# A change to a kernel

A Trainium2 kernel in Tile. Each change is traced through the code before it is run; then its result is given, and at the end why.

## The inputs

From the reference program:

~~~python
kernel_name = 'mk_conv_preact_d1_conv_nchw256_8b64b0'
def setup_inputs(seed: int = 0):
    np.random.seed(seed)
    _w = jnp.asarray
    def _rec_inputs():
        import jax
        import jax.numpy as jnp
        _gk = jax.random.key(seed)
        x = 7.22e-05 + 1 * jax.random.normal(jax.random.fold_in(_gk, 1), (32, 256, 32, 32), jnp.float32)
        return x
    x = _rec_inputs()
    def _L0_conv_setup():
        import jax, jax.numpy as jnp
        import numpy as np
        N_HEADS = 8
        EMBED_C = 256
        OUT_C = 256
        MASK_CENTER = True
        def _to_multihead(t):
            B, C, S = t.shape
            return jnp.transpose(t.reshape(B, N_HEADS, C // N_HEADS, S), (0, 1, 3, 2))
        key = jax.random.key(seed)
        ks = jax.random.split(key, 5)
        B, C, H, W = (32, 256, 32, 32)
        x = jax.random.normal(ks[0], (B, C, H, W), dtype=jnp.float32)
        s = 1.0 / np.sqrt(C)
        q_w = jax.random.normal(ks[1], (EMBED_C, C), dtype=jnp.float32) * s
        q_b = jax.random.normal(ks[2], (EMBED_C,), dtype=jnp.float32) * s
        kv_w = jax.random.normal(ks[3], (EMBED_C + OUT_C, C), dtype=jnp.float32) * s
        kv_b = jax.random.normal(ks[4], (EMBED_C + OUT_C,), dtype=jnp.float32) * s
        return {'x': x, 'q_w': q_w, 'q_b': q_b, 'kv_w': kv_w, 'kv_b': kv_b}
    _L0_conv_all = _L0_conv_setup()
    _L0_conv_in = {k: v for k, v in _L0_conv_all.items() if k in ('q_w', 'q_b', 'kv_w', 'kv_b', )}
    del _L0_conv_all
    return {
        "x": x,
        "L0_conv_q_w": _L0_conv_in["q_w"],
        "L0_conv_q_b": _L0_conv_in["q_b"],
        "L0_conv_kv_w": _L0_conv_in["kv_w"],
        "L0_conv_kv_b": _L0_conv_in["kv_b"],
    }
~~~

## The kernel

This version passes the check below. Parts that the changes do not touch are left out, as marked.

~~~python
import math
from contextlib import ExitStack
import concourse.bass as bass
import concourse.tile as tile
from concourse import mybir
from concourse.masks import make_identity
from concourse._compat import with_exitstack
F32 = mybir.dt.float32
I32 = mybir.dt.int32
AF = mybir.ActivationFunctionType
ALU = mybir.AluOpType
AX = mybir.AxisListType
ENG = mybir.EngineType
PSUM = bass.MemoryType.PSUM
P = 128
HD = 32
CPG = 8
HALF = 512
MASKED = -10000.0
LOWEST = -1.0e30
# ... lines 21 to 23 left out
SHORT = 3 * P
ROW = 64
KEYS = 64
# ... lines 27 to 36 left out
):
    nc = tc.nc
    B, C, H, W = x.shape
    S = H * W
    NG = C // P
    NB = S // P
    NH = S // HALF
    BPH = HALF // P
    SCALE = 1.0 / math.sqrt(HD)
    const = ctx.enter_context(tc.tile_pool(name="const", bufs=1))
# ... lines 47 to 54 left out
    pick = const.tile([P, HD], F32, name="pick")
# ... lines 56 to 58 left out
    nc.gpsimd.affine_select(
        out=avg, in_=avg, pattern=[[-CPG, P // CPG], [0, CPG]],
        compare_op=ALU.is_ge, fill=0.0, base=0, channel_multiplier=1,
    )
    nc.gpsimd.affine_select(
        out=avg, in_=avg, pattern=[[CPG, P // CPG], [0, CPG]],
        compare_op=ALU.is_ge, fill=0.0, base=CPG - 1, channel_multiplier=-1,
# ... lines 66 to 69 left out
    inv_last = const.tile([P, 4, HALF // HD], F32, name="inv_last")
    place = const.tile([P, 1], mybir.dt.uint32, name="place")
    nc.gpsimd.iota(place, pattern=[[0, 1]], base=0, channel_multiplier=1)
# ... lines 73 to 76 left out
    wT = const.tile([P, NG, 3 * C], F32, name="wT")
    qk_bias = const.tile([P, 2, NG], F32, name="qk_bias")
    v_bias_col = const.tile([P, NG], F32, name="v_bias_col")
    def unshifted():
        live = {}
# ... lines 82 to 84 left out
        xpool = tc.alloc_tile_pool(name="xpool", bufs=4)
        def load_part(b, g, cols):
            if (g, cols.start) == (0, 0):
                live["x", b] = xpool.tile([P, NG, S], F32, tag="x", name=f"x_{b}")
            nc.sync.dma_start(out=live["x", b][:, g, cols], in_=x_in[b, :, g, cols])
        def load(b):
            width = S if b else HALF
            for g in range(NG):
                for at in range(0, S, width):
                    load_part(b, g, slice(at, at + width))
        load(0)
        work = tc.alloc_tile_pool(name="work", bufs=2)
        qkpool = tc.alloc_tile_pool(name="qkpool", bufs=2)
        epool = tc.alloc_tile_pool(name="epool", bufs=3)
        small = tc.alloc_tile_pool(name="small", bufs=2)
        dram = tc.alloc_tile_pool(name="dram", bufs=2, space=bass.MemoryType.DRAM)
        ps_s = tc.alloc_tile_pool(name="ps_s", bufs=2, space=PSUM)
        ps_t = tc.alloc_tile_pool(name="ps_t", bufs=1, space=PSUM)
        ps_o = tc.alloc_tile_pool(name="ps_o", bufs=1, space=PSUM)
        pools = [xpool, work, qkpool, epool, small, dram, ps_s, ps_t, ps_o]
        def lone(name):
            return ps_o.tile([P, HALF], F32, tag="acc", name=name)
        def room(name):
            at = live.pop("room", None)
            if at is None:
                at = ps_s.tile([P, 2, HALF], F32, tag="sT", name=name)
                live["room"] = at
                return at[:, 0, :]
            return at[:, 1, :]
        def load_weights(junk):
# ... lines 115 to 118 left out
            for n, w in enumerate((q_w, kv_w[0:C], kv_w[C : 2 * C])):
                live["wn", n] = epool.tile([P, 4, SHORT], F32, tag=f"eh{n}", bufs=1, name=f"wn_{n}")[:, :NG, :C]
                nc.sync.dma_start(out=live["wn", n], in_=w.rearrange("(o p) c -> p o c", p=P))
            nc.sync.dma_start(out=qk_bias[:, 0, :], in_=q_b.rearrange("(g p) -> p g", p=P))
            nc.sync.dma_start(out=qk_bias[:, 1, :], in_=kv_b[0:C].rearrange("(g p) -> p g", p=P))
            nc.sync.dma_start(out=v_bias_col, in_=kv_b[C : 2 * C].rearrange("(g p) -> p g", p=P))
        def turn_weights(n):
            wn = live["wn", n]
            pt = ps_s.tile([P, 2, HALF], F32, tag="sT", name=f"wt_{n}")
            for cc in range(NG):
                for o in range(NG):
                    nc.tensor.transpose(pt[:, cc, o * P : (o + 1) * P], wn[:, o, cc * P : (cc + 1) * P], ident)
            nc.scalar.copy(wT[:, :, n * C : (n + 1) * C], pt[:, :, :C])
        def keep_busy(n, width=P):
# ... lines 133 to 147 stand in the diff
        def norm_channels(b, g):
            if g == 0:
                live["mv", b] = small.tile([P, NG, 2], F32, tag="mv", name=f"mv_{b}")
                live["st", b] = small.tile([P, NG, NH * 6], F32, tag="st", bufs=1, name=f"st_{b}")
            st = live["st", b][:, g, :].rearrange("p (c s) -> p c s", c=NH)
            def one(c):
                nc.vector.bn_stats(st[:, c, :], live["x", b][:, g, c * HALF : (c + 1) * HALF])
            steps = [lambda c=c: one(c) for c in range(NH)]
            if b == 0:
                steps.append(lambda: nc.vector.bn_aggr(live["mv", b][:, g, :], st))
            return steps
# ... lines 159 to 170 left out
        def norm_groups(b):
# ... lines 172 to 174 left out
            return [lambda g=g: nc.vector.bn_aggr(mv[:, g, :], live["eight", b][:, :, g, :]) for g in range(NG)] + [
                lambda: nc.vector.tensor_scalar(mean, mv[:, :, 0], -1.0, None, ALU.mult),
                lambda: nc.vector.tensor_scalar(rstd, mv[:, :, 1], 1e-5, None, ALU.add),
            ]
        def norm_mean(b):
            mv = live["mv", b]
            pm = lone(f"pm_{b}")
            product(pm[:, :NG], avg, mv[:, :, 0])
            live["dev", b] = small.tile([P, NG], F32, tag="dev", bufs=1, name=f"dev_{b}")
# ... lines 184 to 191 left out
        def norm_variance(b):
            pv = lone(f"pv_{b}")
            product(pv[:, :NG], avg, live.pop(("dev", b)))
# ... lines 195 to 204 left out
        def norm_apply(b, hf, g, which=(0, 1)):
            if (g, which[0]) == (0, 0):
                live["xn", b, hf] = work.tile([P, NG, HALF], F32, tag="xn", bufs=2, name=f"xn_{b}_{hf}")
            xn, xt = live["xn", b, hf][:, g, :], live["x", b][:, g, hf * HALF : (hf + 1) * HALF]
            rstd = live["rstd", b][:, g : g + 1]
            for s in which:
                to, of = blocks(xn, s), blocks(xt, s, s == 1)
                if (b, hf, s) == (0, 0, 1):
                    nc.scalar.activation(to, live["less_mean"][:, g], AF.Identity, scale=rstd)
                elif b == 0:
                    nc.vector.tensor_scalar(to, of, live["minus_mean", b][:, g : g + 1], rstd, ALU.add, ALU.mult)
                else:
                    nc.scalar.activation(to, of, AF.Identity, bias=live["shift", b][:, g : g + 1], scale=rstd)
        def project_qk(b, g, n, hf, bank=room):
            key = ("qk"[n], b, g)
            if hf == 0:
                live[key] = qkpool.tile([P, S], F32, tag="qk"[n], name=f"{'qk'[n]}_{b}_{g}")
# ... lines 222 to 231 stand in the diff
            if (g, n, hf) == (1, 1, 0):
                nc.scalar.sem_inc(copied, 1)
        def project_v(b, n, bank=room):
# ... lines 235 to 246 stand in the diff
            def qk(n, g, hf, *bank):
                return lambda: project_qk(b, g, n, hf, *bank)
            def v(n, *bank):
                return lambda: project_v(b, n, *bank)
            early = [lone] if b == 0 else []
            return [
                qk(0, 0, 0, *early), qk(1, 0, 0), qk(0, 0, 1, *early), v(0, *early), qk(1, 0, 1), qk(0, 1, 0, lone),
# ... lines 254 to 279 stand in the diff
            order, waits = [], 0
            for word in VISITS[i][4].split():
                if word == "W":
                    order.append(waits)
# ... lines 284 to 290 stand in the diff
                if isinstance(op, int) or op[2] is None:
                    continue
                later = [
                    m for m in range(n + 1, len(order))
                    if not isinstance(order[m], int) and order[m][2] == op[2] and order[m][0] != op[0]
                ]
                if later:
                    met = [k for k in order[n : later[0]] if isinstance(k, int)]
                    raised[met[-1], op[:2]] = n
            begin = order.index(0)
            ends = {n: k for (k, _), n in raised.items()}
            for n, k in ends.items():
                order_of = [m for m, x in enumerate(order) if x == k and isinstance(x, int)]
# ... lines 304 to 337 stand in the diff
            banks = [ps_s.tile([P, 2, HALF], F32, tag="sT", name=f"sT_{name}_{a}") for a in range(2)]
            tri = ps_t.tile([P, 3 * HALF], F32, tag="tri", name=f"tri_{name}")
            long_of = {j: banks[a][:, n, :] for a in range(2) for n, j in enumerate(heads[a])}
            first, rest = [], []
            for n, op in enumerate(order):
                if isinstance(op, int):
                    live["free", op] = live.get(("free", op), 0) + list(ends.values()).count(op)
                    wait = nc.tensor.wait_ge(bank_free[op], live["free", op])
                    for ins in first:
                        tc.declare_no_dep(wait.ins, ins.ins, reason="the semaphore orders them")
# ... lines 348 to 351 left out
                if op[2] is not None:
                    if n < begin:
                        tc.no_tile_sem_insts.add(ins.ins.name)
                        first.append(ins)
                    else:
                        rest.append(ins)
            for lo in rest:
                for ins in first:
                    tc.declare_no_dep(lo.ins, ins.ins, reason="the semaphore orders them")
            for a in range(2):
                step = heads[a][1] - heads[a][0]
                nc.scalar.activation(e[:, heads[a][0] : heads[a][1] + 1 : step, :], banks[a], AF.Exp)
            if v == N - 3:
                nc.scalar.sem_inc(begun, 1)
            exp = nc.scalar.activation(
                eh[:, :, :wide], tri.rearrange("p (j q) -> p j q", q=SHORT)[:, :, :wide], AF.Exp
            )
            for ins in first:
                tc.add_to_no_dep_group(f"first_{name}", ins.ins)
                tc.add_to_no_dep_group("first", ins.ins)
            tc.declare_no_dep(exp.ins, group=f"first_{name}", reason="through the last products")
            tc.declare_fence(exp.ins, group=f"first_{name}")
            live["e", b, g, "L", i], live["e", b, g, "H", i] = e, eh
            mask(b, g, i)
        def tile_of(b, g, at):
            kind, i, cols = at
            return live["e", b, g, kind, i][:, :, cols]
        def values(b, v, part):
            g, i = divmod(v, len(VISITS))
            hf, *parts = PRODUCTS[i]
            total = sum(map(len, parts))
            for n, (at, kb, of) in enumerate(parts[part], part * len(parts[0])):
                first, last = FIRST[hf] == i and n == 0, LAST[hf] == i and n == total - 1
                if first:
                    live["acc"] = lone(f"acc_{b}_{g}_{hf}")
                acc, e = live["acc"], tile_of(b, g, at)
                for j in range(4):
                    h = 4 * g + j
                    nc.tensor.matmul(
                        acc[HD * j : HD * (j + 1), of], lhsT=live["v", b][:, kb, h * HD : (h + 1) * HD],
                        rhs=e[:, j, :], start=first, stop=last, skip_group_check=True,
                    )
            if part and LAST[hf] == i:
                if (b, g, hf) == (B - 1, NG - 1, NH - 1):
                    live["num", b, NH * g + hf] = acc
                else:
                    num = work.tile([P, HALF], F32, tag="num", bufs=8, name=f"num_{b}_{g}_{hf}")
                    nc.scalar.copy(num, acc)
                    live["num", b, NH * g + hf] = num
        def add_keys(b, v):
            g, i = divmod(v, len(VISITS))
            def one(to, at):
                to = tile_of(b, g, to)
                nc.vector.tensor_add(to, to, tile_of(b, g, at))
            hf = PRODUCTS[i][0]
            if LAST[hf] == i:
                live["sum", b, g, hf] = live["e", b, g, "L", hf]
            return [lambda pair=pair: one(*pair) for pair in ADDS[i]]
        def in_turn(chains):
            chains = [list(c) for c in chains]
            while any(chains):
# ... lines 413 to 415 left out
        def fold(b, n, rows):
            total = live["sum", b, *divmod(n, NH)]
            if (n, rows) == (1, HD):
                nc.gpsimd.drain()
            if (n, rows) == (1, 2 * HD):
                nc.gpsimd.wait_ge(begun, b + 1)
            if (n, rows) == (3, 2 * HD):
                nc.gpsimd.wait_ge(copied, b + 2)
            nc.gpsimd.dma_start(out=total[:rows], in_=total[rows : 2 * rows], accum_op=ALU.add)
        def stack(b, n):
            if n == 0:
                live["folded", b] = work.tile([P, 4, HALF], F32, tag="folded", bufs=1, name=f"folded_{b}")
            total = live.pop(("sum", b, *divmod(n, NH)))
            nc.sync.dma_start(out=live["folded", b][n * HD : (n + 1) * HD], in_=total[:HD])
        def sum_folded(b, heads):
            if heads.start == 0:
                live["rows", b] = small.tile([P, ROW], F32, tag="rows", name=f"rows_{b}")
            def turn(j):
                live["turned", j] = small.tile([P, HALF], F32, tag="turned", name=f"turned_{b}_{j}")
                nc.vector.transpose(live["turned", j], live["folded", b][:, j, :])
            def reduce(j):
                nc.vector.tensor_reduce(
                    live["rows", b][:, j * HALF // HD : (j + 1) * HALF // HD],
                    live.pop(("turned", j)).rearrange("p (k r) -> p k r", r=HD), AX.X, ALU.add,
                )
            return [lambda j=j, f=f: f(j) for f in (turn, reduce) for j in heads]
        def sum_keys(pd, e, of, start=True, stop=True):
            for j in range(4):
                nc.tensor.matmul(
                    pd[HD * j : HD * (j + 1), of], lhsT=pick, rhs=e[:, j, :],
                    start=start, stop=stop, skip_group_check=True,
                )
        def sums(n, parts, more=True):
# ... lines 449 to 451 left out
            for k, (at, of) in enumerate(parts):
                sum_keys(
                    live["pd", n], tile_of(B - 1, n // NH, at), of, start and k == 0, k == len(parts) - 1 and not more
# ... lines 455 to 457 left out
            elif not more:
                live["den", n] = small.tile([P, HALF], F32, tag="den", bufs=2, name=f"den_{n}")
                nc.scalar.copy(live["den", n], live["pd", n])
        def check(b):
            rows = live["rows", b]
            def both():
                nc.vector.scalar_tensor_tensor(in_range, rows, SUM_MIN, in_range, ALU.is_ge, ALU.mult)
                nc.vector.scalar_tensor_tensor(in_range, rows, SUM_MAX, in_range, ALU.is_le, ALU.mult)
            return [both]
        def invert(b, between=lambda: None):
            rows = live["rows", b]
# ... lines 469 to 471 left out
            nc.vector.reciprocal(inv, rows)
# ... lines 473 to 476 left out
            nc.sync.dma_start(
                out=spread.rearrange("a n j (m c) -> (n j m) a c", c=HD), in_=turned.rearrange("p (a c) -> p a c", a=2),
            )
        def with_scores(ahead=0):
            v = live["visit"]
            more = [n for i in range(v + 1, v + 1 + ahead) for n in PROGRAMS[i % len(VISITS)][1].values()]
            nc.sync.wait_ge(bank_free[0], live["free", 0] + more.count(0))
        def spread_inverses(b, h):
            if h == 0:
                live["rb", b] = work.tile([P, 4, HALF], F32, tag="rb", bufs=1, name=f"rb_{b}")
            nc.sync.dma_start(
                out=live["rb", b][h * HD : (h + 1) * HD],
                in_=live["spread", b][h // 2, :, h % 2, :].unsqueeze(0).broadcast_to([HD, 4, HALF]),
            )
        def invert_here(b, n, within=slice(0, HALF)):
            if ("rb", b) not in live:
                live["rb", b] = work.tile([P, 4, HALF], F32, tag="folded", bufs=1, name="rb_last")
            k = (within.stop - within.start) // HD
            turned = small.tile([P, HALF], F32, tag="turned", name=f"turned_{b}_{n}_{within.start}")[:, : k * HD]
            inv = inv_last[:, n, within.start // HD : within.stop // HD]
            return [
                lambda: nc.vector.transpose(turned, live["den", n][:, within]),
                lambda: nc.vector.reciprocal(inv, turned.rearrange("p (k r) -> p k r", r=HD)[:, :, 0]),
                lambda: nc.vector.transpose(
                    live["rb", b][:, n, within].rearrange("p (k r) -> p k r", r=HD),
                    inv.unsqueeze(2).broadcast_to([P, k, HD]),
                ),
            ]
        def finish(b, n, within=slice(0, HALF), later=None, queue=nc.sync):
            g, hf = divmod(n, NH)
# ... lines 507 to 519 stand in the diff
                if later is None:
# ... lines 521 to 530 stand in the diff
            last = inv_last.rearrange("p n k -> p (n k)")
            bounds = [small.tile([P, ROW], F32, tag=tag, name=f"{tag}_last") for tag in ("rows", "inv")]
            nc.gpsimd.tensor_scalar(bounds[0], last, 1.0 / SUM_MAX, None, ALU.is_ge)
            nc.gpsimd.tensor_scalar(bounds[1], last, 1.0 / SUM_MIN, None, ALU.is_le)
            pc = room("pc")
            for n, part in enumerate([in_range] + bounds):
                nc.tensor.matmul(pc[0:1, :ROW], lhsT=ones, rhs=part, start=n == 0, stop=n == 2)
            count = const.tile([1, 1], F32, name="count")
            nc.scalar.activation(pc[0:1, :ROW], pc[0:1, :ROW], AF.Identity, accum_out=count)
            inside = const.tile([1, 1], I32, name="inside")
            nc.scalar.copy(inside, count)
# ... lines 542 to 579 stand in the diff
        FIRST, LAST = (0, 2), (1, 4)
# ... lines 581 to 593 stand in the diff
                (("L", 1, Q(2, 4)), ("D", 3, Q(0, 2))),
# ... lines 595 to 605 stand in the diff
        def when(i, f, where=at):
            where.setdefault(i, []).append(f)
        def prepare(b, whens):
            for n, f in zip(whens, [
                lambda: norm_channels(b, 0), lambda: norm_channels(b, 1), lambda: norm_gather(b), lambda: norm_spread(b),
                lambda: norm_groups(b), lambda: norm_rstd(b),
            ] + [lambda hf=hf, g=g: norm_apply(b, hf, g) for hf, g in ((0, 0), (0, 1), (1, 0))]
              + [lambda s=s: norm_apply(b, 1, 1, (s,)) for s in range(2)]):
                if n is None:
                    in_turn([f() or []])
                elif isinstance(n, tuple):
                    n[1].setdefault(n[0], []).insert(len(beside.get(n[0], ())) if n[1] is beside else 0, f)
                else:
                    when(n, f, after)
        def between():
            for chain in live["chains"]:
                if chain:
                    chain.pop(0)()
                    return
        PROJECT = (-5, -4, -2, -3, 0, 1, 1, -1, 2, 4, 3, 6)
        PREPARE = (-13, -12, -10, -10, -9, -8, -7, -6, -4, -4, -3)
        SUMS = (4, 6, 8, 11)
        STACK = (6, 9, 11, 14)
        LOAD = 5
        SPREAD = (1, 1, 3, 4)
        FINISH = (N + 11, N + 11, N + 12, N + 13)
        every = range(4)
        ALIGN = 52, 0, 16
        with tc.manual_schedule(engines={ENG.PE, ENG.Activation, ENG.DVE, ENG.Pool, ENG.SP}):
            junk = small.tile([P, 1], F32, tag="most", name="junk")
            nc.scalar.activation(junk, ones, AF.Exp)
            load_weights(junk)
            for _ in range(ALIGN[0]):
                nc.vector.drain()
            for _ in range(ALIGN[1]):
                nc.gpsimd.wait_ge(live["arrived"], 1)
            keep_busy(56, HD)
# ... lines 643 to 645 left out
            keep_busy(6, HD)
            odd = work.tile([P, 4, HALF], F32, tag="folded", bufs=1, name="less_mean")[:, 0, :]
            live["less_mean"] = odd.rearrange("p (g n t) -> p g n t", g=NG, t=P)
            for g in range(NG):
                nc.scalar.activation(
                    live["less_mean"][:, g], blocks(live["x", 0][:, g, :HALF], 1, True), AF.Identity,
# ... lines 652 to 657 left out
            for _ in range(ALIGN[2]):
                nc.sync.drain()
            norm_deviation(0)
            norm_variance(0)
            turn_weights(0)
            norm_rstd(0)
            for hf in range(NH):
                for g in range(NG):
                    norm_apply(0, hf, g)
                if hf == 0:
                    turn_weights(1)
                    keep_busy(1)
                    turn_weights(2)
                    nc.vector.tensor_scalar_mul(qk_bias[:, 0, :], qk_bias[:, 0, :], SCALE)
            units = projections(0)
            for n, f in zip((None, None, 0, None, 0, 1, 1, 1) + PROJECT[8:], units):
                if n is None:
                    f()
                else:
                    when(n, f)
            if B > 1:
                prepare(1, (None, None, None, None, (1, beside), 2, 3, 4, 6, 6, 7))
            for b in range(B):
                first, last = b * N, b == B - 1
                if b >= 1:
                    for n, f in zip(PROJECT, projections(b)):
                        when(first + n, f)
                if b >= 2:
                    for n in range(NG * NH):
                        cols = slice(n % NH * HALF, (n % NH + 1) * HALF)
                        v = max(first - 2 * N + LOAD, 0)
                        if n % NH == 0:
                            when(v, lambda n=n: with_scores(n // NH))
                        when(v, lambda b=b, n=n, cols=cols: load_part(b, n // NH, cols))
                    prepare(b, [
                        (first + n, {5: at}.get(k, beside)) if k in (0, 1, 4, 5) else first + n for k, n in enumerate(PREPARE)
                    ])
                if not last:
                    for n in every:
                        v = first + SUMS[n]
                        when(v, lambda b=b, n=n: fold(b, n, 2 * HD), at if n == 0 else after)
                        when(v + 1, lambda b=b, n=n: fold(b, n, HD), after)
                        when(first + STACK[n], lambda b=b, n=n: stack(b, n), at if n else after)
                    late = b == B - 2
                    v = first + N + (4 if late else 5)
                    when(v, lambda b=b: sum_folded(b, every[:2]), beside)
                    when(v + 1, lambda b=b: sum_folded(b, every[2:]), beside)
# ... lines 705 to 710 left out
                    if not late:
                        when(first + FINISH[0], lambda b=b: check(b), beside)
                    for n in every:
                        v = first + (N + 8 + n // 2 if late else FINISH[n])
                        later = None if late else lambda send, first=first, v=v, n=n: when(*((first + 2 * N + 3, send) if n < 2 else (v + 1, send, after)))
                        when(v, lambda b=b, n=n, later=later: finish(b, n, later=later), beside)
                else:
                    when(first + 4, lambda: sums(0, WHOLE_OF[:1], False), after)
                    when(first + 7, lambda: sums(1, WHOLE_OF[1:2], False))
                    when(first + 8, lambda: sums(2, WHOLE_OF[2:3] + FIRST_ROWS, False))
                    for n, v in enumerate((6, 7, 8)):
                        when(first + v, lambda b=b, n=n: in_turn([invert_here(b, n)]), after)
                        when(first + v, lambda b=b, n=n: in_turn([finish(b, n)]), after)
            for i in range(B * N + 1):
                live["visit"] = i
                live.pop("room", None)
                if i < B * N:
                    scores(*divmod(i, N))
                b, v = divmod(i - 1, N)
                if i == B * N:
                    sums(3, FOURTH, False)
                live["chains"] = [f() for f in beside.pop(i, ())]
                if i:
                    values(b, v, 0)
                for f in at.pop(i, ()):
# ... lines 736 to 740 left out
                if i == B * N - 1:
                    sums(3, WHOLE_OF[3:] + SECOND + THIRD)
                for f in after.pop(i, ()):
                    f()
            assert not at and not after and not beside
# ... lines 746 to 748 left out
        for ins in nc.cur_bb.bb.instructions:
            if "TilePoolBoundary op=release" in ins.concise():
                tc.declare_no_dep(ins, group="first", reason="exponentials behind them are waited for")
        return inside
    def shifted():
        with ExitStack() as inner:
            pool = inner.enter_context(tc.tile_pool(name="g_pool", bufs=1))
            ps = inner.enter_context(tc.tile_pool(name="g_ps", bufs=1, space=PSUM))
            v_bias = pool.tile([P, C], F32, name="v_bias")
            nc.sync.dma_start(out=v_bias, in_=kv_b[C : 2 * C].rearrange("(o c) -> o c", o=1).broadcast_to([P, C]))
# ... lines 759 to 761 left out
            nc.gpsimd.iota(hidden_i, pattern=[[-P, NB]], base=S, channel_multiplier=-1)
# ... lines 763 to 766 left out
            nc.gpsimd.affine_select(
                out=mask, in_=mask, pattern=[[-1, 2 * S]],
                compare_op=ALU.is_gt, fill=LOWEST, base=S, channel_multiplier=1,
# ... lines 770 to 772 left out
            nc.gpsimd.affine_select(
                out=head_rows, in_=head_rows, pattern=[[-HD, 4]],
                compare_op=ALU.is_ge, fill=0.0, base=0, channel_multiplier=1,
            )
            nc.gpsimd.affine_select(
                out=head_rows, in_=head_rows, pattern=[[HD, 4]],
                compare_op=ALU.is_ge, fill=0.0, base=HD - 1, channel_multiplier=-1,
# ... lines 780 to 782 left out
            for j in range(4):
                nc.gpsimd.memset(head_cols[:, j * (P + HD) : j * (P + HD) + HD], 1.0)
            with tc.For_i(0, B, 1) as b:
                xt = pool.tile([P, NG, S], F32, name="g_x")
                nc.sync.dma_start(out=xt, in_=x_in[bass.ds(b, 1)].rearrange("o p g s -> p (o g) s"))
                mv = pool.tile([P, NG, 2], F32, name="g_mv")
                for g in range(NG):
                    st = pool.tile([P, NH, 6], F32, name="g_st")
                    for c in range(NH):
                        nc.vector.bn_stats(st[:, c, :], xt[:, g, c * HALF : (c + 1) * HALF])
                    nc.vector.bn_aggr(mv[:, g, :], st)
                pp = ps.tile([P, HALF], F32, name="g_pp")
                nc.tensor.matmul(pp[:, :NG], lhsT=avg, rhs=mv[:, :, 0], start=True, stop=True)
                mean = pool.tile([P, NG], F32, name="g_mean")
                nc.scalar.activation(mean, pp[:, :NG], AF.Identity, scale=-1.0)
                dev = pool.tile([P, NG], F32, name="g_dev")
                nc.gpsimd.tensor_tensor(dev, mv[:, :, 0], mean, ALU.add)
# ... lines 800 to 805 left out
                xn = pool.tile([P, NG, S], F32, name="g_xn")
# ... lines 807 to 821 left out
                with tc.For_i(0, NG, 1) as g:
                    qk = pool.tile([P, 2 * S], F32, name="g_qk")
                    for n in range(2):
                        nc.gpsimd.tensor_copy(still, wT[:, :, bass.ds(n * C + g * P, P)])
                        for hf in range(NH):
                            for cc in range(NG):
                                nc.tensor.matmul(
                                    pp, lhsT=still[:, cc, :], rhs=xn[:, cc, hf * HALF : (hf + 1) * HALF],
# ... lines 830 to 837 left out
                    with tc.For_i(0, NB, 1) as i, tc.For_i(0, 4, 1) as j:
# ... lines 839 to 873 left out
                        cols = bass.ds(g * S + i * P, P)
# ... lines 875 to 886 left out
def kernel(**inputs):
# ... lines 888 to 894 left out
    for name in _INS:
        a = _np.ascontiguousarray(inputs[name])
        arrays[f"in_{name}_dram"] = a
        args.append(nc.dram_tensor(f"in_{name}_dram", a.shape, _mybir.dt.from_np(a.dtype), kind="ExternalInput").ap())
    shape = inputs["x"].shape
    args.append(nc.dram_tensor("out_0_dram", shape, _mybir.dt.float32, kind="ExternalOutput").ap())
# ... lines 901 to 904 left out
~~~

## The check

Each version is built for the chip and then run in the instruction-level simulator with its race detector on. The run must end, and the outputs must be finite and agree with the reference within bounds. A version can fail by a data race, a semaphore race, a deadlock, NaN or inf, wrong values, a read of memory that it has not written, or a refusal by the build. The simulator fills memory that was never written with NaN and refuses most reads of bytes that still belong to an earlier tile. Tile gives a tile its slot at its first write; tiles of one tag take their slots in the order in which the code first writes them, while other ready work may be reordered; a deadlock over slots is found when the kernel is built.

## Change 1, to the kernel above

~~~diff
--- before.py
+++ after.py
@@ -133,15 +133,12 @@
             pt = ps_s.tile([P, 2, HALF], F32, tag="sT", name="busy")
             for _ in range(n):
                 nc.tensor.matmul(pt[:width, 0, :width], lhsT=ident[:, :width], rhs=ident[:, :width], start=True, stop=True)
-        def product(out, lhsT, rhs, start=True, stop=True, more=1):
+        def product(out, lhsT, rhs, start=True, stop=True):
             for c in range(P // HD):
-                part, n = slice(HD * c, HD * (c + 1)), more if c == 0 else 1
-                width = rhs.shape[-1] // n
-                for k in range(n):
-                    cols = slice(k * width, (k + 1) * width)
-                    nc.tensor.matmul(
-                        out[part, cols], lhsT=lhsT[:, part], rhs=rhs[:, cols], start=start, stop=stop, skip_group_check=True
-                    )
+                part = slice(HD * c, HD * (c + 1))
+                nc.tensor.matmul(
+                    out[part], lhsT=lhsT[:, part], rhs=rhs, start=start, stop=stop, skip_group_check=True
+                )
         def blocks(tokens, s, turned=False):
             of = tokens.rearrange("p (n t) -> p n t", t=P)[:, s::2, :]
             return of[:, :, ::-1] if turned else of
@@ -222,10 +219,12 @@
             cols = slice(hf * HALF, (hf + 1) * HALF)
             pp = bank(f"pp_{b}_{g}_{n}_{hf}")
             for cc in range(NG):
-                product(
-                    pp, wT[:, cc, n * C + g * P : n * C + (g + 1) * P], live["xn", b, hf][:, cc, :],
-                    start=cc == 0, stop=cc == NG - 1, more=2 if (g, n, cc) == (0, 0, NG - 1) else 1,
-                )
+                of = live["xn", b, hf][:, cc, :]
+                for s in range(2):
+                    product(
+                        blocks(pp, s), wT[:, cc, n * C + g * P : n * C + (g + 1) * P], blocks(of, s, n == 0 and s == 1),
+                        start=cc == 0, stop=cc == NG - 1,
+                    )
             nc.scalar.activation(
                 live[key][:, cols], pp, AF.Identity, bias=qk_bias[:, n, g : g + 1], scale=(SCALE, 1.0)[n],
             )
@@ -235,12 +234,12 @@
             if n == 0:
                 live["v", b] = work.tile([P, NB, C], F32, tag="v", name=f"v_{b}")
             pp = bank(f"ppv_{b}_{n}").rearrange("p (s c) -> p s c", c=C)
-            hf, at = divmod(2 * n * P, HALF)
+            hf, at = divmod(2 * n, BPH)
             for s in range(2):
-                tokens = slice(at + s * P, at + (s + 1) * P)
                 for cc in range(NG):
                     product(
-                        pp[:, s, :], live["xn", b, hf][:, cc, tokens], wT[:, cc, 2 * C : 3 * C], start=cc == 0, stop=cc == NG - 1,
+                        pp[:, s, :], live["xn", b, hf][:, cc, (at + s) * P : (at + s + 1) * P], wT[:, cc, 2 * C : 3 * C],
+                        start=cc == 0, stop=cc == NG - 1,
                     )
             nc.scalar.copy(live["v", b][:, 2 * n : 2 * n + 2, :], pp)
         def projections(b):
@@ -254,26 +253,36 @@
                 qk(1, 1, 0), v(1), v(2), v(3), qk(0, 1, 1), qk(1, 1, 1, lone),
             ]
         def both(label, kb, first, width, at=0):
-            return [(label, c, at, kb, first, width) for c in (0, KEYS)]
-        def row(kb, blocks, more=()):
+            return [(label, c, [at], kb, first, width) for c in (0, KEYS)]
+        def pair(kb):
             return [
-                ("o", 0, 0, kb + 1, (kb + 1) * P, KEYS), ("o", KEYS, 0, kb + 1, (kb + 1) * P, P),
-                ("e", 0, KEYS, kb, kb * P, blocks * P),
-                ("e", KEYS, P, kb, kb * P + KEYS, blocks * P - KEYS),
-            ] + list(more)
+                ("e", 0, [0], kb, kb * P, 2 * P), ("e", KEYS, [KEYS], kb, kb * P + KEYS, 2 * P - KEYS),
+                ("o", 0, [2 * P], kb + 1, (kb + 1) * P + KEYS, KEYS), ("o", KEYS, [0, 2 * P], kb + 1, (kb + 1) * P, P),
+            ]
         def pieces(i):
             kb, first, short, _, _ = VISITS[i]
             ops = {}
             for j in range(4):
-                for label, c, at, k, q, width in short:
-                    at += j * SHORT
-                    while width:
-                        bank = at // HALF
-                        n = min(width, (bank + 1) * HALF - at)
-                        ops.setdefault((j, label, bank), []).append((j, c, bank, at, k, q, n))
-                        at, q, width = at + n, q + n, width - n
+                for label, c, places, k, q, width in short:
+                    width //= len(places)
+                    parts = {}
+                    for n, at in enumerate(places):
+                        at, of, left = at + j * SHORT, q + n * width, width
+                        while left:
+                            bank = at // HALF
+                            n = min(left, (bank + 1) * HALF - at)
+                            parts.setdefault(bank, []).append((at, of, n))
+                            at, of, left = at + n, of + n, left - n
+                    for bank, of in parts.items():
+                        step = of[-1][0] - of[0][0]
+                        ops.setdefault((j, label, bank), []).append(
+                            (j, c, bank, of[0][0], k, of[0][1], sum(n for _, _, n in of), step)
+                        )
                 for label, a, b in (("L", 0, HALF), ("La", 0, HALFBANK), ("Lb", HALFBANK, HALF)):
-                    ops[j, label, None] = [(j, c, None, a, kb, first + a, b - a) for c in (0, KEYS)]
+                    ops[j, label, None] = [(j, c, None, a, kb, first + a, b - a, 0) for c in (0, KEYS)]
+                if i == 0:
+                    ops[j, "L", None] = [(j, 0, None, 0, kb, first, HALF, 0), (j, KEYS, None, KEYS, kb, first + KEYS, HALF - KEYS, 0)]
+                    ops[j, "z", None] = [(j, KEYS, None, 0, BPH, BPH * P + KEYS, KEYS, 0)]
             return ops
         def program(i):
             named = pieces(i)
@@ -284,7 +293,7 @@
                     waits += 1
                 else:
                     j, label = int(word[0]), word[1:]
-                    key = (j, label, None) if label[0] == "L" else (j, label[:-1], int(label[-1]))
+                    key = (j, label, None) if label[0] in "Lz" else (j, label[:-1], int(label[-1]))
                     order += named[key]
             raised = {}
             for n, op in enumerate(order):
@@ -304,34 +313,44 @@
                 assert n < begin <= order_of[0]
             return order, ends, begin
         def score(b, g, to, op):
-            j, c, _, at, kb, first, width = op
+            j, c, _, at, kb, first, width, step = op
             rows = slice(HD * j, HD * (j + 1))
+            to, of = to[c : c + KEYS, at : at + max(width, step + width // 2)], live["q", b, g][rows, first : first + width]
+            if step:
+                to, of = [part.rearrange("p (a t) -> p a t", t=width // 2) for part in (to, of)]
+                to = to[:, :: 2 * step // width, :]
             return nc.tensor.matmul(
-                to[c : c + KEYS, at : at + width], lhsT=live["k", b, g][rows, kb * P + c : kb * P + c + KEYS],
-                rhs=live["q", b, g][rows, first : first + width], start=True, stop=True, skip_group_check=True,
+                to, lhsT=live["k", b, g][rows, kb * P + c : kb * P + c + KEYS], rhs=of, start=True, stop=True, skip_group_check=True
             )
-        def select(to, of, odd):
+        def select(to, of, odd=0, first=0):
             nc.gpsimd.affine_select(
-                out=to, in_=of, pattern=[[0, 4], [(1, -1)[odd], P]], compare_op=ALU.is_gt, fill=0.0, base=0,
-                channel_multiplier=(-1, 1)[odd],
+                out=to, in_=of, pattern=[[0, 4], [1, to.shape[-1]]], compare_op=ALU.is_gt, fill=0.0,
+                base=first - (P - 1 if odd else 0), channel_multiplier=1 if odd else -1,
             )
         def mask(b, g, i):
             e, eh = live["e", b, g, "L", i], live["e", b, g, "H", i]
             if i == 0:
-                select(e[:, :, :P], e[:, :, :P], 0)
+                corner = live["e", b, g, "C", i] = epool.tile([P, 4, P], F32, tag="c", bufs=1, name=f"corner_{b}_{g}")
+                select(corner[:, :, KEYS:], e[:, :, :KEYS], first=KEYS)
+                select(e[:, :, :P], e[:, :, :P])
                 nc.gpsimd.memset(e[0:1, :, 0:1], 1.0)
+                nc.gpsimd.tensor_copy(corner[:KEYS, :, KEYS:], eh[:KEYS, :, :KEYS])
+                select(eh[:, :, :P], eh[:, :, :P], 1)
+            elif i == 2:
+                select(live["e", b, g, "C", 0][:, :, :KEYS], eh[:, :, :KEYS])
                 select(eh[:, :, :P], eh[:, :, :P], 1)
             elif i < 4:
-                square = epool.tile([P, 4, 2 * P], F32, tag="d", bufs=3, name=f"diagonal_{b}_{g}_{i}")
+                square = epool.tile([P, 4, 2 * P], F32, tag="d", bufs=2, name=f"diagonal_{b}_{g}_{i}")
                 live["e", b, g, "D", i] = square
-                for s in range(2):
-                    select(square[:, :, s * P : (s + 1) * P], eh[:, :, (1 - s) * KEYS : (3 - s) * KEYS], s)
+                select(square[:, :, :P], eh[:, :, :P])
+                for n in (0, 1):
+                    select(square[:, :, P + n * KEYS : P + (n + 1) * KEYS], eh[:, :, 2 * n * P : 2 * n * P + KEYS], 1, n * KEYS)
         def scores(b, v):
             g, i = divmod(v, len(VISITS))
             name = f"{b}_{g}_{i}"
             _, _, short, sooner, _ = VISITS[i]
             order, ends, begin = PROGRAMS[i]
-            wide = max(at + width for _, _, at, _, _, width in short)
+            wide = max(at[-1] + width // len(at) for _, _, at, _, _, width in short)
             e = epool.tile([P, 4, HALF], F32, tag="e0" if i < 2 else "e", bufs=4 if i < 2 else 3, name=f"e_{name}")
             eh = epool.tile([P, 4, SHORT], F32, tag=f"eh{(b * N + v) % 3}", bufs=1, name=f"eh_{name}")
             heads = [sooner, [j for j in range(4) if j not in sooner]]
@@ -507,13 +526,8 @@
             cols = slice(hf * HALF + within.start, hf * HALF + within.stop)
             num, rb, xt = live["num", b, n], live["rb", b][:, n, within], live["x", b]
             num = num[:, within]
-            start, count = within.start // P, (within.stop - within.start) // P
-            def add(s):
-                nc.vector.scalar_tensor_tensor(
-                    blocks(rb, s), blocks(num, s, (start + s) % 2 == 1), v_bias_col[:, g : g + 1],
-                    blocks(xt[:, g, cols], s), ALU.add, ALU.add,
-                )
             def end():
+                nc.vector.scalar_tensor_tensor(rb, num, v_bias_col[:, g : g + 1], xt[:, g, cols], ALU.add, ALU.add)
                 if cols.start == 0:
                     nc.vector.tensor_copy(rb[:, 0:1], xt[:, g, 0:1])
                 send = lambda: queue.dma_start(out=x_out[b, :, g, cols], in_=rb)
@@ -521,10 +535,7 @@
                     send()
                 else:
                     later(send)
-            parts = min(count, 2)
-            return [lambda: nc.vector.tensor_mul(num, num, rb)] + [lambda s=s: add(s) for s in range(parts - 1)] + [
-                lambda: (add(parts - 1), end())
-            ]
+            return [lambda: nc.vector.tensor_mul(num, num, rb), end]
         def end_last(b):
             both = [slice(0, HALF - P), slice(HALF - P, HALF)]
             in_turn([invert_here(b, 3, part) for part in both])
@@ -542,38 +553,36 @@
             in_turn([finish(b, 3, part, queue=nc.sync if part.start == 0 else nc.scalar) for part in both])
             return inside
         Q = lambda a, b: slice(int(a * P), int(b * P))
-        WHOLE = "1s0 2s1 3s2 0L 2L 1L 3L W 0s0 1s1 W 2s2"
         VISITS = [
-            (0, 0, both("s", 1, P, 3 * P), (0, 2), WHOLE),
-            (0, HALF, row(2, 2), (2, 3), "2e2 1e1 3La 0e0 0o0 3Lb 2L 1L 0L W 3e2 3o2 2e1 W 1o0 2o1 1e0"),
             (
-                1, HALF, row(4, 1, both("x", 5, 6 * P, P + KEYS, P + KEYS)), (2, 3),
-                "1e1 2x2 0x0 3Lb 0o0 1x1 2Lb 0e0 3La 1Lb 2La W 0Lb 3o2 1La 3x2 W 2o1 0La 2e1 1o0 3e2 1e0 2x1",
+                0, 0, [
+                    ("y", 0, [0], 4, 4 * P + KEYS, KEYS), ("s", 0, [KEYS], 1, P + KEYS, 3 * P - KEYS),
+                    ("s", KEYS, [0], 1, P, 3 * P),
+                ], (2, 3), "2s2 0z 1s1 0y0 3L 0s0 2L 1z 1L 3z 2z 0L W 3s2 2s1 2y1 W 1s0 3y2 1y0",
             ),
+            (0, HALF, pair(2), (2, 3), "1o1 2o2 3La 0o0 1e1 0e0 2L 1L 3Lb 0L W 3o2 2e1 3e2 W 1o0 1e0 2o1"),
             (
-                2, HALF, row(6, 2, both("x", 5, 7 * P + KEYS, KEYS, 2 * P + KEYS)), (0, 1),
-                "3x2 1o0 2o1 0Lb 1e0 2e1 3e2 1Lb 3o2 0La 2Lb 1La 3Lb W 0o0 2La 0e0 3La 1e1 0x0 W 2e2 2x2 1x1",
+                1, HALF, [
+                    ("a", 0, [0], 4, 4 * P, KEYS), ("o", 0, [KEYS], 5, 5 * P + KEYS, 3 * P - KEYS),
+                    ("o", KEYS, [0], 5, 5 * P, 3 * P),
+                ], (2, 3), "2o2 1o1 3L 0o0 0a0 2L 1L 0L W 3o2 2o1 2a1 W 1o0 1a0 3a2",
             ),
-            (3, HALF, both("s", 4, 5 * P, 3 * P), (0, 2), WHOLE),
+            (2, HALF, pair(6), (2, 3), "1o1 2o2 3La 0o0 1e1 0e0 2L 1L 3Lb 0L W 3o2 2e1 3e2 W 1o0 1e0 2o1"),
+            (3, HALF, both("s", 4, 5 * P, 3 * P), (0, 2), "1s0 2s1 3s2 0L 2L 1L 3L W 0s0 1s1 W 2s2"),
         ]
         N = NG * len(VISITS)
         PROGRAMS = [program(i) for i in range(len(VISITS))]
         PRODUCTS = [
             (0, [], [(("L", 0, Q(0, 4)), 0, Q(0, 4))]),
             (
-                0, [(("H", 0, Q(0, 3)), 1, Q(1, 4)), (("H", 1, Q(1.5, 2.5)), 2, Q(3, 4))],
+                0, [(("H", 0, Q(0, 3)), 1, Q(1, 4)), (("H", 1, Q(1, 2)), 2, Q(3, 4))],
                 [(("D", 1, Q(0, 1)), 2, Q(2, 3)), (("D", 1, Q(1, 2)), 3, Q(3, 4))],
             ),
             (1, [(("L", 1, Q(0, 4)), 0, Q(0, 4))], [(("L", 2, Q(0, 4)), 1, Q(0, 4))]),
-            (
-                1, [(("L", 3, Q(0, 4)), 2, Q(0, 4)), (("H", 2, Q(1.5, 3)), 5, Q(2, 3.5))], [
-                    (("H", 3, Q(2.5, 3)), 5, Q(3.5, 4)),
-                    (("D", 2, Q(0, 1)), 4, Q(0, 1)), (("D", 2, Q(1, 2)), 5, Q(1, 2)),
-                ],
-            ),
+            (1, [(("L", 3, Q(0, 4)), 2, Q(0, 4)), (("H", 2, Q(0, 3)), 5, Q(1, 4))], [(("C", 0, Q(0, 1)), 4, Q(0, 1))]),
             (
                 1, [(("L", 4, Q(0, 4)), 3, Q(0, 4)), (("H", 4, Q(0, 3)), 4, Q(1, 4))], [
-                    (("H", 3, Q(1.5, 2.5)), 6, Q(3, 4)), (("D", 3, Q(0, 1)), 6, Q(2, 3)), (("D", 3, Q(1, 2)), 7, Q(3, 4)),
+                    (("H", 3, Q(1, 2)), 6, Q(3, 4)), (("D", 3, Q(0, 1)), 6, Q(2, 3)), (("D", 3, Q(1, 2)), 7, Q(3, 4)),
                 ],
             ),
         ]
@@ -581,13 +590,13 @@
         ADDS = [
             [],
             [
-                (("L", 0, Q(1, 4)), ("H", 0, Q(0, 3))), (("L", 0, Q(3, 4)), ("H", 1, Q(1.5, 2.5))),
+                (("L", 0, Q(1, 4)), ("H", 0, Q(0, 3))), (("L", 0, Q(3, 4)), ("H", 1, Q(1, 2))),
                 (("L", 0, Q(2, 4)), ("D", 1, Q(0, 2))),
             ],
-            [(("L", 1, Q(2, 3.5)), ("H", 2, Q(1.5, 3))), (("L", 1, Q(0, 4)), ("L", 2, Q(0, 4)))],
+            [(("L", 1, Q(1, 4)), ("H", 2, Q(0, 3))), (("L", 1, Q(0, 4)), ("L", 2, Q(0, 4)))],
             [
-                (("L", 1, Q(3, 4)), ("H", 3, Q(1.5, 2.5))), (("L", 1, Q(0, 2)), ("D", 2, Q(0, 2))),
-                (("L", 1, Q(3.5, 4)), ("H", 3, Q(2.5, 3))), (("L", 1, Q(0, 4)), ("L", 3, Q(0, 4))),
+                (("L", 1, Q(0, 1)), ("C", 0, Q(0, 1))), (("L", 1, Q(3, 4)), ("H", 3, Q(1, 2))),
+                (("L", 1, Q(0, 4)), ("L", 3, Q(0, 4))),
             ],
             [
                 (("L", 1, Q(1, 4)), ("H", 4, Q(0, 3))), (("L", 1, Q(0, 4)), ("L", 4, Q(0, 4))),
@@ -595,11 +604,10 @@
             ],
         ]
         WHOLE_OF = [(("L", n % NH, Q(0, 4)), Q(0, 4)) for n in range(NG * NH)]
-        FIRST_ROWS = [(("H", 0, Q(0, 3)), Q(1, 4)), (("D", 1, Q(0, 2)), Q(2, 4)), (("H", 1, Q(1.5, 2.5)), Q(3, 4))]
-        SECOND = [(("L", 2, Q(0, 4)), Q(0, 4)), (("H", 2, Q(1.5, 3)), Q(2, 3.5))]
+        FIRST_ROWS = [(("H", 0, Q(0, 3)), Q(1, 4)), (("D", 1, Q(0, 2)), Q(2, 4)), (("H", 1, Q(1, 2)), Q(3, 4))]
+        SECOND = [(("L", 2, Q(0, 4)), Q(0, 4)), (("H", 2, Q(0, 3)), Q(1, 4))]
         THIRD = [
-            (("L", 3, Q(0, 4)), Q(0, 4)), (("D", 2, Q(0, 2)), Q(0, 2)),
-            (("H", 3, Q(1.5, 2.5)), Q(3, 4)), (("H", 3, Q(2.5, 3)), Q(3.5, 4)),
+            (("L", 3, Q(0, 4)), Q(0, 4)), (("C", 0, Q(0, 1)), Q(0, 1)), (("H", 3, Q(1, 2)), Q(3, 4)),
         ]
         FOURTH = [(("D", 3, Q(0, 2)), Q(2, 4)), (("L", 4, Q(0, 4)), Q(0, 4)), (("H", 4, Q(0, 3)), Q(1, 4))]
         at, after, beside = {}, {}, {}
~~~

### Trace

1. The hunks, in the diff's order:
 - `product` loses `more`; each quadrant gets one matmul on `out[part]`.
 - `project_qk` calls `product` once per `cc` and per block parity `s`, into `blocks(pp, s)`; for q the odd blocks of `xn` are read reversed.
 - `project_v` is re-indexed by `BPH`.
 - `both`, `pair` and `pieces` get lists of places, a `step` field and a label `z`.
 - `program` takes `z` as an L-type label.
 - `score` takes a stepped output; `select` takes `first`.
 - `mask` gains a corner tile (tag "c", bufs=1); tag "d" goes from 3 to 2.
 - `finish` becomes one add; the visit, product, add and sum tables are rewritten.

2. Token order. `norm_apply` stores odd blocks of `xn` reversed. k and v read `xn` as stored; q reads odd blocks with `[:, :, ::-1]`, which turns them back. So query columns are in natural order and keys in odd blocks are reversed. `finish` adds `num` and `xt` with no turn, which agrees. A negative step is along the free dimension only, so the partition rule of SBUF is untouched.

3. `project_v`: for n=0, hf, at = 0, 0; n=1 gives 0, 2; n=3 gives 1, 2. Columns `(at + s) * P` equal the old `at + s * P`. The order is s outside, cc inside: parity 0 completes both cc before parity 1 starts. Values are unchanged.

4. Tables for visit 0. Head 1 starts at 384 in `tri`: y at 384..448 (bank 0); s rows 0..63 at 448..768, split at 512; s rows 64..127 at 384..768. The names `1y0 1s0 1s1` exist. Head 2 starts at 768: `2y1 2s1 2s2`. Head 3 lies wholly in bank 2. `z` puts block-4 keys 64..127 against queries 576..639 into L columns 0..63, rows 64..127; L for c=KEYS starts at column 64, so every column is written.

5. Program waits for visit 0: `2s2` is met by `3s2` after wait 0, `1s1` by `2s1` after wait 0, `0y0` and `0s0` by `1s0` after wait 1. All three come before `begin`, so the printed assert holds. Visit 1: `2o2` by `3o2`, `1o1` by `2e1`, `0o0` by `1o0`; the same shape. Some lines of `scores` are left out.

6. The stepped score. For head 3 in visit 1, o rows 64..127 have places 1152 and 1408, both bank 2: step 256, width 128. The slice length is max(128, 256+64) = 320, five groups of 64, taken with `2*256//128` = 4: groups 0 and 4, offsets 0 and 256. Head 2 has 768 and 1024 in two banks, so two ops with step 0. The view fits.

7. Masks. Is every byte of the corner written before use? At i=0 the select fills columns 64..127 on all rows from `e`; rows 0..63 are then replaced by `eh[:KEYS, :, :KEYS]`, the y scores, before `eh` is masked. Columns 0..63 come at i=2 from `a` scores (rows 0..63), and rows 64..127 fail `col > p`. Readers come at i=3. The even test is `first + col - p > 0`; the odd test is `p + col + first - 127 > 0`, the causal rule with key 127-p. One slot of "c" suffices: its readers belong to index 3 of the same group, before the next group's index 0. The suspicion closes there.

8. D tiles at i=1 and 3: the even half is `eh[:P]`, the odd half from columns 0..63 and 256..319, with `first` 0 and 64; `wide` is 320. In the odd half at `first` 0, rows 0..63 give at most 63+63-127 < 0, so they are zero. `H 1, Q(1, 2)` holds block-2 keys against queries of block 3. Tables of adds and sums use the same coordinates. Two slots of "d" serve the D tiles of i=1 and i=3, released by Tile after their readers.

9. The projection's accumulation. `pp` is one bank, 512 fp32. The loop reads:
 `for cc in range(NG):` ... `for s in range(2):` `product(blocks(pp, s), ..., start=cc == 0, stop=cc == NG - 1)`.
 NG = 256/128 = 2. For quadrant 0 the matmuls are, in order:
 - cc=0, s=0, start: columns 0..127 and 256..383;
 - cc=0, s=1, start: columns 128..255 and 384..511;
 - cc=1, s=0, no start: columns 0..127 and 256..383;
 - cc=1, s=1, no start: columns 128..255 and 384..511.
 Does the second start touch the first group's bits? The Trainium skill's page on PSUM says a starting matmul clears the written-bits of the whole 2 KiB bank on the quadrants it writes, whichever columns it covers, and that two groups open at once in one bank and quadrant cannot both start. So after the second line the bits of columns 0..127 and 256..383 are clear while their data remains. The third matmul then overwrites them with the cc=1 product alone. The fourth finds its bits set and adds.

10. Does another line save it? The `c` loop inside `product` visits all four quadrants before the next call, so every quadrant sees the same sequence of four. The removed form issued a start only on a full-width matmul; its `more=2` split came at cc == NG-1, with start False. The new loop holds no such care. `skip_group_check=True` keeps a group check from objecting. Only the activation reads the bank afterwards, and it takes the overwritten sums.

11. Size of the effect. For every b, g, n and hf, q and k at even blocks contain only input channels 128..255; half of the 256-channel contraction is lost, plus bias. Odd blocks are right. Scores among even blocks, and between even and odd ones, change by their own order of magnitude, and so do the softmax weights. All numbers stay finite. The range check on the sums sees somewhat smaller scores, so nothing printed would send the run to the shifted path.

12. Weighing. Geometry, masks, programs and slots close. The fault in step 9 is certain on every schedule, since the four matmuls stand in one TensorE queue in program order. It raises no error and leaves no unwritten bytes. The remaining doubt is whether the simulator clears bits over the bank as the chip does. The forecast is finite output with wrong values.

Verdict before the run: it gives wrong values (chance of passing: 20 in 100).

### Result

The version read memory that it had not written, or went out of bounds.

~~~text
RuntimeError: Attempt to read data for sbuf tensor k_0_0_349 (id: 34) accessed memory that's uninitialized
~~~

## Trying a fix

The message names `k_0_0`, the keys of batch 0, group 0. Change 1 gave visit 0 the pieces `y` and `z`, which read key block 4 (columns 512 to 639) and queries 576 to 639: both in half 1. Batch 0 runs `qk(0, 0, 1)` and `qk(1, 0, 1)` only from `at[0]`, after `scores` of visit 0, so those columns are unwritten. The same slip recurs: `PROJECT` puts `qk(1, 0, 1)` at 0 for later batches, and `qk(1, 1, 1)` at 6, after visit 5, group 1's first. Both halves must precede `scores`. Half 1 moves before the loop, to -1 (trading places with `v(1)`, first used at 2) and to 4; there `lone` would collide with the open accumulator, so it takes `room`. Step 9's separate clearing fault would show next, so each parity finishes its sum before the other starts.

~~~diff
--- before.py
+++ after.py
@@ -219,7 +219,7 @@
             cols = slice(hf * HALF, (hf + 1) * HALF)
             pp = bank(f"pp_{b}_{g}_{n}_{hf}")
-            for cc in range(NG):
-                of = live["xn", b, hf][:, cc, :]
-                for s in range(2):
+            for s in range(2):
+                for cc in range(NG):
+                    of = live["xn", b, hf][:, cc, :]
                     product(
                         blocks(pp, s), wT[:, cc, n * C + g * P : n * C + (g + 1) * P], blocks(of, s, n == 0 and s == 1),
@@ -251,5 +251,5 @@
             return [
                 qk(0, 0, 0, *early), qk(1, 0, 0), qk(0, 0, 1, *early), v(0, *early), qk(1, 0, 1), qk(0, 1, 0, lone),
-                qk(1, 1, 0), v(1), v(2), v(3), qk(0, 1, 1), qk(1, 1, 1, lone),
+                qk(1, 1, 0), v(1), v(2), v(3), qk(0, 1, 1), qk(1, 1, 1),
             ]
         def both(label, kb, first, width, at=0):
@@ -631,5 +631,5 @@
                     chain.pop(0)()
                     return
-        PROJECT = (-5, -4, -2, -3, 0, 1, 1, -1, 2, 4, 3, 6)
+        PROJECT = (-5, -4, -2, -3, -1, 1, 1, 0, 2, 4, 3, 4)
         PREPARE = (-13, -12, -10, -10, -9, -8, -7, -6, -4, -4, -3)
         SUMS = (4, 6, 8, 11)
@@ -679,5 +679,5 @@
                     nc.vector.tensor_scalar_mul(qk_bias[:, 0, :], qk_bias[:, 0, :], SCALE)
             units = projections(0)
-            for n, f in zip((None, None, 0, None, 0, 1, 1, 1) + PROJECT[8:], units):
+            for n, f in zip((None, None, None, None, None, 1, 1, 1) + PROJECT[8:], units):
                 if n is None:
                     f()
~~~

Every key and query half that visits 0 and 5 read is now projected before their scores, and `xn` of half 1 is complete by -3. At 4, `v(3)` and `qk(1, 1, 1)` share one `room` tile, a pairing already used, and `ps_s` keeps its bufs=2, so no PSUM is added. A second start in `project_qk` now clears only the bits of a finished sum. The left-out semaphore lines and the rewritten score programs, not yet run to the end, carry the remaining risk. Chance of passing: 70 in 100.

The patched version passed the check.

The run confirms that with the projections moved ahead nothing is read unwritten, and that the outputs pass; the patched version was not run on a chip. It does not test the loop swap in `project_qk` alone, so "would show next" stays unproven. The patch cures the order and keeps the change, with two projections of batch 0 now ahead of the loop.

## Why change 1 failed

The deciding rule, from the check and the code, is that a plain matmul may not read columns of its operands before those columns are written. In the kernel before the change, visit 0 used key blocks 0 and 1 and queries below 512, which protected the same schedule. The code settles the chip: the manual schedule puts the read first, so the products take whatever SBUF held.

The trace in hindsight. Step 4 missed the fault. It wrote "`z` puts block-4 keys 64..127 against queries 576..639" and checked only where the output lands. It assumed those keys and queries existed. Step 7 asked who writes the corner; no step asked it of q and k. The place of `scores` ahead of `at.pop` would have answered.

Step 12's "leaves no unwritten bytes" is true of the fault in step 9, which is its subject, but not of the version as a whole, so its forecast of finite output with wrong values was false. The simulator's clearing of bits was also not the only doubt left. Step 11's "All numbers stay finite" falls with it: it did not reckon with the unwritten keys and queries, which the simulator fills with NaN. Step 11's claim that nothing would send the run to the shifted path was argued, not shown.

Steps 9 and 10 found a second real fault by the PSUM page's rule. The failing run stopped before any output was compared, and the patch mended both faults together, so its effect on the output was not shown. The patched version lacks it: `for s in range(2):` now stands outside `for cc in range(NG):`.

To carry over. When a change makes code read data that it did not read there before, check that the write of that data comes ahead of the read on every path. Here that means each new block's projection against the place of `scores` in the loop, for the first batch, later batches and the second group.
